# A change to a kernel

A Trainium2 kernel in raw Bass. Each change is traced through the code before it is run; then its result is given, and at the end why.

## The inputs

From the reference program:

~~~python
kernel_name = 'mk_decoder_preln_d1_seqx_r4_597c94'
~~~

The reference program's inputs, by name, type and shape:

~~~text
x: float32 [16, 256, 256]
ctx_1024: float32 [16, 256, 256]
mask_BxS2_bf0: bool [16, 256]
L0_attn_W_qk: float32 [256, 256]
L0_attn_W_v: float32 [256, 256]
L0_attn_alibi_slope: float32 [1]
L0_xattn_wq: float32 [256, 256]
L0_xattn_wk: float32 [256, 256]
L0_xattn_wv: float32 [256, 256]
L0_xattn_wfc: float32 [256, 256]
L0_ffn_w_gate: float32 [256, 8]
L0_ffn_w_gate_up: float32 [8, 256, 2048]
L0_ffn_w_down: float32 [8, 1024, 256]
~~~

## The kernel

This version passes the check below. Parts that the changes do not touch are left out, as marked.

~~~python
from contextlib import ExitStack
import numpy as np
import concourse.bass as bass
from concourse import mybir
F32 = mybir.dt.float32
F16 = mybir.dt.float16
U32 = mybir.dt.uint32
I32 = mybir.dt.int32
U8 = mybir.dt.uint8
ALU = mybir.AluOpType
ACT = mybir.ActivationFunctionType
AX = mybir.AxisListType
B, S, D = 16, 256, 256
P = 128
NT = S // P
NC = D // P
# ... lines 17 to 20 left out
SCALE = float(D) ** -0.5
# ... lines 22 to 26 left out
SLOT = 128
# ... lines 28 to 31 left out
HALF = SLOT // 2
# ... lines 33 to 46 left out
DUMMY = E * REGION
ENTRIES = DUMMY + SLOT
# ... lines 49 to 51 left out
WSCALE, RSCALE, ASCALE = 128.0, 32.0, 32.0
PSCALE, XSCALE = 128.0, 32.0
UNSCALE = 1 / (PSCALE * XSCALE)
# ... lines 55 to 58 left out
def decoder_layer(nc, x, ctx_t_in, mask, mask_t_in, w_qk, w_v, slope, wq, wk, wv, wfc, w_gate, w_gu, w_down, out):
    with ExitStack() as stack:
# ... lines 61 to 63 left out
        def ab(name, shape, dt=F32):
            return attention.enter_context(nc.sbuf_tensor(name, shape, dt))
# ... lines 66 to 71 left out
        entries = nc.dram_tensor("entries", [ENTRIES, 2], F32, kind="Internal").ap()
        normed = nc.dram_tensor("normed", [B * S + SLOT, 2 * D], F16, kind="Internal").ap()
        gu_split = nc.dram_tensor("gu_split", [E, P, 2, NC * 2 * F], F16, kind="Internal").ap()
        down_split = nc.dram_tensor("down_split", [E, P, 2, FC * D], F16, kind="Internal").ap()
# ... lines 76 to 83 left out
        mask_u8 = sb("mask_u8", [B, S], U8)
        mask_t8 = sb("mask_t8", [P, NT, B], U8)
# ... lines 86 to 91 left out
        x_res = sb("x_res", [P, B * NT, D])
# ... lines 93 to 129 left out
        count_i = sb("count_i", [1, E], I32)
        slots_i = sb("slots_i", [1, E], I32)
# ... lines 132 to 148 left out
        slot_tab = sb("slot_tab", [1, 3, NSLOT], I32)
        units_i = sb("units_i", [1, E], I32)
        odd_i = sb("odd_i", [1, E], I32)
# ... lines 152 to 156 left out
        half_id = sb("half_id", [1, 2 * MIXED])
        half_add = sb("half_add", [1, MIXED, 2])
        half_q = sb("half_q", [1, 2 * MIXED])
        half_past = sb("half_past", [1, 2 * MIXED, E])
        half_jump = sb("half_jump", [1, 2 * MIXED, E])
        half_r = sb("half_r", [1, 2 * MIXED])
        half_r1 = sb("half_r1", [1, 2 * MIXED])
        half_e = sb("half_e", [1, 2 * MIXED])
        half_ec = sb("half_ec", [1, 2 * MIXED])
        is_pair = sb("is_pair", [1, MIXED])
        pair_r = sb("pair_r", [1, MIXED, 2])
        pair_r1 = sb("pair_r1", [1, MIXED, 2])
        pair_e = sb("pair_e", [1, MIXED, 2])
        pair_r2 = sb("pair_r2", [1, MIXED, 2])
        pair_e1 = sb("pair_e1", [1, MIXED, 2])
        half_move = sb("half_move", [1, MIXED, 2])
        half_void = sb("half_void", [1, MIXED, 2])
        half_any = sb("half_any", [1, MIXED, 2])
        half_last = sb("half_last", [1, MIXED, 2])
        half_tab = sb("half_tab", [1, 3, MIXED, 2], I32)
        entry_b = sb("entry_b", [HALF, MIXED, 2])
        place_b = sb("place_b", [HALF, STREAMS], U32)
        slot_entry = sb("slot_entry", [P, NSLOT, 2])
        row_i = sb("row_i", [P, STREAMS], U32)
        place_i = sb("place_i", [P, STREAMS], U32)
        slot_gate = sb("slot_gate", [P, STREAMS])
        w_piece = ab("w_piece", [P, 2, CHUNKS, CHUNK])
# ... lines 184 to 191 stand in the diff
        ctx_h = ab("ctx_h", [P, 2, NC, S], F16)
        xn2_h = ab("xn2_h", [P, 2, NC, S], F16)
        x_in = ab("x_in", [P, 2, NT, D])
        ctx_in = ab("ctx_in", [P, 2, NC, S])
# ... lines 196 to 220 stand in the diff
        xn3_h = ab("xn3_h", [P, 2, NT, 2 * D], F16)
        xn3_t = ab("xn3_t", [P, NT, 2 * NC, P], F16)
        attention.close()
        wgu_sb, wd_sb = [], []
        for j in range(STREAMS):
            wgu_sb.append(sb(f"wgu_sb{j}", [P, 2, NC * 2 * F], F16))
            wd_sb.append(sb(f"wd_sb{j}", [P, 2, FC * D], F16))
        rows = sb("rows", [P, STREAMS, 2 * D], F16)
        GAP = 2720
        sb("under_wfc", [P, GAP], U8)
        rows_t = sb("rows_t", [P, STREAMS, 2 * NC, SLOT], F16)
        silu_g = sb("silu_g", [P, 2, 2 * SLOT])
        act_t = sb("act_t", [P, 2, 2 * SLOT])
        act_hi = sb("act_hi", [P, FP, 2 * SLOT], F16)
        act_lo = sb("act_lo", [P, FP, 2 * SLOT], F16)
        y_sb = sb("y_sb", [P, STREAMS, D])
        second = x_res[:].rearrange("p t d -> p (t d)").bitcast(F16)
        wgu_b = [second[:, 0:2 * NC * 2 * F].rearrange("p (a n) -> p a n", a=2)]
        wd_b = [second[:, 2 * NC * 2 * F:2 * (NC * 2 * F + FC * D)].rearrange("p (a n) -> p a n", a=2)]
        for i in range(1, 3):
            wgu_b.append(sb(f"wgu_b{i}", [P, 2, NC * 2 * F], F16)[:])
        wd_b.append(sb("wd_b1", [P, 2, FC * D], F16)[:])
        wd_b.append(second[:, 2 * (NC * 2 * F + FC * D):].rearrange("p (a n) -> p a n", a=2))
        def second_of(m):
            return m % 3
        s_ring = [bank(f"s_ring{i}") for i in range(2)]
        t_ring = [bank(f"t_ring{i}") for i in range(2)]
        pv = bank("pv")
        front = [bank(f"front{i}") for i in range(2)]
        tail = bank("tail")
        gu_ring = front + t_ring
        def bank_a(n):
            return t_ring[0] if isinstance(n, int) and n == 1 else front[0]
        def bank_b(n):
            return t_ring[1] if isinstance(n, int) and n == 1 else front[1]
        def bank_v(n):
            return pv if isinstance(n, int) and n < 2 else front[0]
        down_banks = [s_ring[0], pv]
# ... lines 259 to 270 left out
        xnt_ps, xnt_sb, xnt_lo, q1_ps, q1_sb, v1_ps, v1_sb = map(
            sem, "xnt_ps xnt_sb xnt_lo q1_ps q1_sb v1_ps v1_sb".split())
        sc_ps, s1_step, nmax1_sb, p1_sb, rsum1_sb = map(sem, "sc_ps s1_step nmax1_sb p1_sb rsum1_sb".split())
        p1t_ps, p1t_sb, at_ps, x1_sb = map(sem, "p1t_ps p1t_sb at_ps x1_sb".split())
        xn2t_ps, xn2t_sb, xn2t_lo, ctxt_sb, ctxt_lo = map(sem, "xn2t_ps xn2t_sb xn2t_lo ctxt_sb ctxt_lo".split())
# ... lines 276 to 281 left out
        st_ps, exp_sb, pv_ps, o_sb = map(sem, "st_ps exp_sb pv_ps o_sb".split())
# ... lines 283 to 289 left out
        scattered, entry_free, normed_out = sems("scattered"), sem("entry_free"), sems("normed_out")
# ... lines 291 to 317 left out
        def _(sp):
# ... lines 319 to 398 left out
            def k_rows(half, at, p):
                for r in range(2):
                    o = at + HD * r
                    sp.dma_start(k_stack[o:o + HD, p, r], half[64 * r:64 * r + 64].rearrange("p c q -> p (c q)")
                                 ).then_inc(k_stacked[p], 16)
            def q_rows(half, at, p):
                sp.dma_start(q_stack[at:at + Q_ROWS, p], half[:].rearrange("p c q -> p (c q)")).then_inc(q_stacked[p], 16)
# ... lines 406 to 499 left out
                             ).then_inc(second_in[i], 16)
                if m >= 3:
                    sp.wait_ge(down_ps, MIX + m - 3 + 1)
                sp.dma_start(wd_b[i], down_split[bass.ds(e, 1)].rearrange("e p a n -> p (e a) n"), cond=real
                             ).then_inc(second_in[i], 16)
            def transpose_rows(j, g):
                sp.wait_ge(rows_in[j], 16 * g + 16)
                sp.sem_inc(sp_passed, 1)
                sp.dma_start_transpose(rows_t[:, j], rows[:, j]).then_inc(rows_t_in[j], 16)
            def first_entries():
                sp.wait_ge(table_sb, 1)
                sp.wait_ge(scattered[1], 64 * (EARLY_TOKENS // 2) + 16)
                sp.wait_ge(scattered[0], 64 * (EARLY_TOKENS - EARLY_TOKENS // 2))
                entries_at(0, 0)
            def next_entries(j):
                sp.wait_ge(row_sb, STREAMS)
                entries_at(STREAMS + j, j)
            def fronts_done():
                sp.wait_ge(x1_sb, B)
                sp.wait_ge(xn2t_lo, B)
                sp.wait_ge(ctxt_lo, B)
                sp.wait_ge(v2_ps, B)
                sp.wait_ge(qlo_sb, B)
                for p in range(2):
                    sp.wait_ge(k_stacked[p], 16 * K_STACKS * (B // 2))
                    sp.wait_ge(q_stacked[p], 16 * Q_STACKS * (B // 2))
            def load_first(j):
                if j < 2:
# ... lines 528 to 533 stand in the diff
            def first_rows(j):
                sp.wait_ge(exp_sb, 16 * (B - 1))
                transpose_rows(j, 0)
            def reload_gate_up(s, j):
                e, new = expert(s + STREAMS), other(s + STREAMS)
                sp.wait_ge(gu_ps, FP * s + FP)
                load_gate_up(e, j, new)
            def reload_rows(s, j, g):
                sp.wait_ge(gu_ps, FP * s + FP)
                transpose_rows(j, g + 1)
            def reload_down(s, j):
                e, new = expert(s + STREAMS), other(s + STREAMS)
                sp.wait_ge(down_ps, s + 1)
                load_down(e, j, new)
            def entries_ahead(s, j):
                sp.wait_ge(row_sb, s + STREAMS + 1)
                entries_at(s + 2 * STREAMS, j)
            def ending():
                first_entries()
                entries_at(2, 2)
                entries_at(1, 1)
                load_first(0)
                entries_at(3, 3)
                transpose_normed(B - 3, 1)
                first_rows(0)
                load_first(1)
                load_first_down(0)
                load_first(2)
# ... lines 562 to 628 left out
            for p in range(2):
                sp.wait_ge(scattered[p], 64 * (B // 2) + (16 if p == 1 else 0))
# ... lines 631 to 648 left out
        def _(pool):
# ... lines 650 to 675 left out
            nc.gpsimd.iota(fill_i[:], pattern=[[1, ENTRIES // P]], base=0, channel_multiplier=ENTRIES // P
# ... lines 677 to 698 left out
            nc.gpsimd.affine_select(out=ident[:], in_=ident[:], compare_op=ALU.not_equal, fill=1.0, base=0,
                                    pattern=[[-1, P]], channel_multiplier=1).then_inc(pool_const, 1)
            nc.gpsimd.affine_select(out=tri[:], in_=tri[:], compare_op=ALU.is_gt, fill=0.0, base=0,
                                    pattern=[[1, P]], channel_multiplier=-1).then_inc(pool_const, 1)
            def alibi_select():
                pool.wait_ge(alibi_set, 1)
                nc.gpsimd.affine_select(out=alibi[:, 0:P], in_=alibi[:, 0:P], compare_op=ALU.is_ge, fill=NEG, base=0,
                                        pattern=[[-1, P]], channel_multiplier=1).then_inc(alibi_masked, 1)
                nc.gpsimd.affine_select(out=alibi[:, P:P + S], in_=alibi[:, P:P + S], compare_op=ALU.is_ge, fill=NEG,
# ... lines 708 to 711 left out
            def scatter_part(p, i):
                nc.gpsimd.indirect_dma_start(
                    out=entries, out_offset=bass.IndirectOffsetOnAxis(ap=pos_i[:, p, i:i + 1], axis=0),
                    in_=entry[:, p, i], in_offset=None).then_inc(scattered[p], 16)
            def scatter_first(c, p, u):
                pool.wait_ge(scattered[1 - p], 64 * u + (FILL if p == 0 else 0))
# ... lines 718 to 731 left out
            def ctx_rest(n):
                rest(ctx_t, ctx_h, ctxt_sb, ctxt_lo, n)
            def xn2_rest(n):
                rest(xn2_t, xn2_h, xn2t_sb, xn2t_lo, n)
            def out_rest(c):
                rest(o_nt, o_nh, ont_sb, ont_lo, c)
            def xn3_rest(c, p):
                pool.wait_ge(xn3_hi, c + 1)
                nc.gpsimd.tensor_tensor(xn3_h[:, p, :, D:2 * D], xn3[:], xn3_h[:, p, :, 0:D], ALU.subtract
# ... lines 741 to 777 left out
            def fill_entries():
                pool.wait_ge(fill_step, 3)
                nc.gpsimd.dma_start(entries.rearrange("(p j) w -> p j w", p=P), fill[:]).then_inc(scattered[1], FILL)
# ... lines 781 to 821 left out
            def scatter_halves(s, j, g):
                pool.wait_ge((y0_sb, y1_sb)[j % 2], 2 * g + j // 2 + 1)
                for h, places in enumerate((place_i, place_b)):
                    half = slice(HALF * h, HALF * h + HALF)
                    pool.wait_ge(y_out, scattered_by(s - 1) + 16 * h)
                    nc.gpsimd.indirect_dma_start(
                        out=out, out_offset=bass.IndirectOffsetOnAxis(ap=places[0:HALF, j:j + 1], axis=0),
                        in_=y_sb[half, j], in_offset=None, compute_op=ALU.add).then_inc(y_out, 16)
# ... lines 830 to 904 left out
            with pool.Fori(2, GROUPS - 2) as g:
                for j in range(STREAMS):
                    gather(STREAMS * g + STREAMS + j, j, g + 1)
                    scatter_results(STREAMS * g + j, j, g)
            for s in range(MIX, MIX + MIXED):
                gather(s + STREAMS, s % STREAMS, s // STREAMS + 1)
                scatter_halves(s, s % STREAMS, s // STREAMS)
            for s in range(FULL, NSLOT):
                scatter_results(s, s % STREAMS, s // STREAMS)
            pool.wait_ge(y_out, 16 * (NSLOT + MIXED))
        @block.scalar
        def _(act):
            def copy(to, frm):
                return nc.scalar.activation(to, frm, ACT.Copy)
            def as_chunks(bank_):
                return bank_[:].rearrange("p (c n) -> p c n", c=NC)
            act.wait_ge(ones_set, 1)
            for p in range(2):
                nc.scalar.activation(k_stack[:, p].rearrange("p r j q -> p (r j q)").bitcast(F32),
                                     ones[:, 0:1].to_broadcast([P, HJ * S]), ACT.Copy, scale=0.0).then_inc(k_zeroed, 1)
            def weight_hi(i):
                act.wait_ge(raw_loaded[i], 16)
                nc.scalar.activation(w_split[:, i, HI], w_raw[:, i], ACT.Copy, scale=PSCALE).then_inc(w_hi, 1)
            weight_hi(WQK)
            def f_xnt(n):
                act.wait_ge(xnt_ps, n + 1)
                nc.scalar.activation(xn_t[:], as_chunks(bank_a(n)), ACT.Copy, scale=XSCALE)
# ... lines 932 to 941 stand in the diff
                nc.scalar.activation(p1[:, P:P + S], s1[:, P:P + S], ACT.Exp, bias=nmax1[:, 1:2],
                                     accum_out=sum1[:, 1:2]).then_inc(p1_sb, 1)
            def f_probs_t(n):
                act.wait_ge(p1t_ps, n + 1)
# ... lines 946 to 957 stand in the diff
                act.wait_ge(q_ps, n + 1)
                if not isinstance(n, int) or n > 0:
                    act.wait_ge(q_stacked[q], 16 * Q_STACKS * u)
                nc.scalar.activation(q_hi[:], as_chunks(bank_b(n)), ACT.Copy, scale=HSCALE * UNSCALE).then_inc(qhi_sb, 1)
            def f_k(n, q, u):
                act.wait_ge(k_ps, n + 1)
                if not isinstance(n, int) or n > 0:
                    act.wait_ge(k_stacked[q], 16 * K_STACKS * u)
                nc.scalar.activation(k_hi[:], as_chunks(bank_b(n)), ACT.Copy, scale=UNSCALE).then_inc(khi_sb, 1)
            def f_v2(n, p):
                act.wait_ge(v2_ps, n + 1)
                if not isinstance(n, int) or n >= 2:
                    act.wait_ge(pv_ps, 8 * n - 8)
                nc.scalar.activation(v_aug[:, p, :, :, 0:HD], bank_v(n)[:].rearrange("p (t h d) -> p t h d", t=NT, h=H),
                                     ACT.Copy, scale=UNSCALE).then_inc(v2_sb, 1)
            def h_max(s):
                act.wait_ge(nmt_ps, s + 1)
# ... lines 975 to 990 stand in the diff
                nc.scalar.activation(o_nh[:, HI], as_chunks(tail), ACT.Copy, scale=XSCALE).then_inc(ont_sb, 1)
            def t_xn3(c, p, u):
                act.wait_ge(ln3_done, c + 1)
                act.wait_ge(normed_out[p], 16 * u + 16)
                act.wait_ge(xn3t_in, 16 * c + 16)
                act.sem_inc(act_passed, 1)
                copy(xn3_h[:, p, :, 0:D], xn3[:]).then_inc(xn3_hi, 1)
            def t_gate(c):
                act.wait_ge(logits_sb, c + 1)
                nc.scalar.activation(gexp[:], logits[:], ACT.Exp, scale=1 / (RSCALE * PSCALE)).then_inc(gexp_sb, 1)
            def split_hi(k, i, p, u):
                act.wait_ge(piece_in[p], 16 * CHUNKS * u)
                if isinstance(k, int) and k == 0:
                    act.wait_ge(w_lo, 2 * i + 2)
                elif i == 0:
                    act.wait_ge(piece_split, CHUNKS * k)
                    act.wait_ge(piece_out, 16 * CHUNKS * k)
                nc.scalar.activation(w_halves[:, i, 0], w_piece[:, p, i], ACT.Copy, scale=WSCALE)
                nc.scalar.activation(w_scaled[:, i], w_piece[:, p, i], ACT.Copy, scale=WSCALE).then_inc(piece_hi, 1)
            def iteration(b, p, h, c, t, s, f, n):
                if f:
                    f_xnt(b + 2)
                    f_ctxt(b + 2, p, h + 1)
                    split_hi(b + 2, 0, p, h + 2)
                    f_q1(b + 2)
                if c:
                    t_ont(b - 1)
                if f:
                    f_k(b + 2, 1 - p, h + p + 1)
                if t:
                    h_exp(b, 0, 0)
                    h_exp(b, 0, 1)
                if f:
                    split_hi(b + 2, 1, p, h + 2)
                if t:
                    h_exp(b, 1, 0)
                    h_exp(b, 1, 1)
                if f:
                    f_probs(b + 2)
                    f_v1(b + 2)
                if t:
                    h_exp(b, 2, 0)
                    h_exp(b, 2, 1)
                if f:
                    f_probs_t(b + 2)
                if t:
                    h_exp(b, 3, 0)
                    h_exp(b, 3, 1)
                if c:
                    t_xn3(b - 1, 1 - p, h + p - 1)
                if t:
                    h_out(b, p, 0)
                if f:
                    split_hi(b + 2, 2, p, h + 2)
                if t:
                    h_exp(b, 4, 0)
                    h_exp(b, 4, 1)
                    h_out(b, p, 1)
                    h_exp(b, 5, 0)
                    h_exp(b, 5, 1)
                    h_exp(b, 6, 0)
                    h_exp(b, 6, 1)
                    h_out(b, p, 2)
                if c:
                    t_gate(b - 1)
                if f:
                    f_xn2t(b + 2)
                if t:
                    h_exp(b, 7, 0)
                    h_exp(b, 7, 1)
                    h_out(b, p, 3)
                if f:
                    f_v2(b + 2, p)
                if s:
                    h_max(b + 1)
                if f:
                    f_q(b + 2, 1 - p, h + p + 1)
            def gate_hi():
                act.wait_ge(gate_loaded, 16)
# ... lines 1070 to 1075 stand in the diff
                f_xnt(0)
                weight_hi(2)
                weight_hi(3)
                weight_hi(4)
                f_q1(0)
                f_k(0, 1, 0)
                weight_hi(5)
                gate_hi()
                f_xnt(1)
                f_probs(0)
                f_v1(0)
                f_v2(0, 0)
                f_probs_t(0)
                f_ctxt(1, 1, 0)
                split_hi(0, 0, 0, 1)
                split_hi(0, 1, 0, 1)
                f_q1(1)
                split_hi(0, 2, 0, 1)
                f_k(1, 0, 1)
                f_xn2t(0)
                f_probs(1)
                f_v1(1)
                f_probs_t(1)
                f_q(0, 1, 0)
                f_v2(1, 1)
                split_hi(1, 0, 1, 1)
                split_hi(1, 1, 1, 1)
                split_hi(1, 2, 1, 1)
# ... lines 1104 to 1108 left out
            def act_round(s, f):
# ... lines 1110 to 1115 left out
                copy(act_hi[:, f], act_t[:, f % 2]).then_inc(ahi_sb, 1)
            def result(s, j):
                act.wait_ge(down_ps, s + 1)
                act.wait_ge(place_sb, s + 1)
                if not isinstance(s, int) or s >= STREAMS:
                    act.wait_ge(y_out, scattered_by(s - STREAMS))
                nc.scalar.activation(y_sb[:, j], down_banks[j % 2][:, 0:D], ACT.Copy, scale=slot_gate[:, j:j + 1]
                                     ).then_inc(y0_sb, 1)
            def gate_silu(s, f):
                act.wait_ge(gu_ps, FP * s + f + 1)
                if not isinstance(s, int) or s > 0 or f >= 2:
                    act.wait_ge(act_sb, FP * s + f - 1)
                nc.scalar.activation(silu_g[:, f % 2], gu_ring[f][:, 0:2 * SLOT], ACT.Silu,
                                     scale=1 / (WSCALE * RSCALE)).then_inc(silu_sb, 1)
            def slot(s, j):
                for f in range(FP):
                    gate_silu(s, f)
                    if f >= 1:
                        act_round(s, f - 1)
                    if f == 2 and j % 2 == 1:
                        result(s - 1, j - 1)
                act_round(s, FP - 1)
            def put_max():
                act.wait_ge(nmt_sb, B)
                nc.scalar.dma_start(q_stack[MAX_ROW:MAX_ROW + 2, 1], nmax_t[:]).then_inc(max_stacked[1], 16)
            def ending():
                h_exp(B - 2, 0, 0)
                h_exp(B - 2, 0, 1)
                h_exp(B - 2, 1, 0)
                h_exp(B - 2, 1, 1)
                t_ont(B - 3)
                h_exp(B - 2, 2, 0)
                h_exp(B - 2, 2, 1)
                h_exp(B - 2, 3, 0)
                h_out(B - 2, 0, 0)
                h_exp(B - 2, 3, 1)
                h_exp(B - 2, 4, 0)
                h_exp(B - 2, 4, 1)
                h_out(B - 2, 0, 1)
                h_exp(B - 2, 5, 0)
                h_exp(B - 2, 5, 1)
                t_xn3(B - 3, 1, B // 2 - 2)
                h_exp(B - 2, 6, 0)
                h_out(B - 2, 0, 2)
                h_exp(B - 2, 6, 1)
                h_exp(B - 2, 7, 0)
                h_exp(B - 2, 7, 1)
                h_out(B - 2, 0, 3)
                h_max(B - 1)
                put_max()
                t_gate(B - 3)
                h_exp(B - 1, 0, 0)
                h_exp(B - 1, 0, 1)
                h_exp(B - 1, 1, 0)
                h_exp(B - 1, 1, 1)
                h_exp(B - 1, 2, 0)
                h_out(B - 1, 1, 0)
                t_ont(B - 2)
                h_exp(B - 1, 2, 1)
                h_exp(B - 1, 3, 0)
                h_exp(B - 1, 3, 1)
                h_exp(B - 1, 4, 0)
                h_exp(B - 1, 4, 1)
                h_exp(B - 1, 5, 0)
                h_out(B - 1, 1, 1)
                h_exp(B - 1, 5, 1)
                t_xn3(B - 2, 0, B // 2 - 1)
                h_exp(B - 1, 6, 0)
                h_out(B - 1, 1, 2)
                h_exp(B - 1, 6, 1)
                h_exp(B - 1, 7, 0)
                h_exp(B - 1, 7, 1)
                h_out(B - 1, 1, 3)
                t_gate(B - 2)
                gate_silu(0, 0)
                gate_silu(0, 1)
                act_round(0, 0)
                gate_silu(0, 2)
                gate_silu(0, 3)
                act_round(0, 1)
                act_round(0, 2)
                gate_silu(1, 0)
                gate_silu(1, 1)
                act_round(0, 3)
                act_round(1, 0)
                gate_silu(1, 2)
                gate_silu(1, 3)
                act_round(1, 1)
                act_round(1, 2)
                result(0, 0)
                gate_silu(2, 0)
                gate_silu(2, 1)
                t_ont(B - 1)
                act_round(1, 3)
                gate_silu(2, 2)
                act_round(2, 0)
                act_round(2, 1)
                act_round(2, 2)
                gate_silu(2, 3)
                gate_silu(3, 0)
                gate_silu(3, 1)
                act_round(2, 3)
                t_xn3(B - 1, 1, B // 2 - 1)
# ... lines 1219 to 1267 left out
        def _(vec):
# ... lines 1269 to 1271 left out
                    o = nc.vector.bn_stats(st[:, t], src[:, t])
                o.then_inc(step, 1)
            def aggregate(k, st, mo, step):
                vec.wait_ge(step, LN_STEPS * k + 1)
                vec.sem_inc(vec_passed, 1)
                for t in range(NT):
                    o = nc.vector.bn_aggr(mo[:, t], st[:, t])
                o.then_inc(step, 1)
            def variance(k, mo, ve, step, var):
                vec.wait_ge(step, LN_STEPS * k + 2)
                nc.vector.tensor_scalar(ve, mo[:, :, 1], EPS_LN, None, ALU.add).then_inc(var, 1)
            def normalise(src, dst, k, mo, rs, rst, done):
                vec.wait_ge(rst, k + 1)
                for t in range(NT):
                    o = nc.vector.tensor_scalar(dst[:, t], src[:, t], mo[:, t, 0:1], rs[:, t:t + 1],
                                                ALU.subtract, ALU.mult)
                o.then_inc(done, 1)
            def residual(m):
                return x_res[:, bass.ds(m * NT, NT)]
            def f_stats1(n, p, u):
                vec.wait_ge(x_loaded[p], 16 * u + 16)
                if not isinstance(n, int) or n > 0:
                    vec.wait_ge(ln1_done, n)
                stats_of(x_in[:, p], stats, ln1_step)
            def f_aggr1(n):
                aggregate(n, stats, moments[:, 0], ln1_step)
            def f_var1(n):
# ... lines 1299 to 1304 stand in the diff
                                               ).then_inc(s1_step, 1)
            def f_row_max(n):
                vec.wait_ge(s1_step, n + 1)
                nc.vector.tensor_reduce(nmax1[:, 0:1], s1[:, 0:P], AX.X, ALU.max, negate=True)
                nc.vector.tensor_reduce(nmax1[:, 1:2], s1[:, P:P + S], AX.X, ALU.max, negate=True
                                        ).then_inc(nmax1_sb, 1)
            def f_sums(n):
                vec.wait_ge(p1_sb, n + 1)
                nc.vector.reciprocal(rsum1[:], sum1[:]).then_inc(rsum1_sb, 1)
            def f_attn(n, p):
                vec.wait_ge(at_ps, n + 1)
                vec.wait_ge(rsum1_sb, n + 1)
                for t in range(NT):
                    o = nc.vector.scalar_tensor_tensor(
                        x_res[:, bass.ds(n * NT + t, 1)].rearrange("p a d -> p (a d)"),
                        bank_b(n)[:, t * D:(t + 1) * D], rsum1[:, t:t + 1], x_in[:, p, t], ALU.mult, ALU.add)
                o.then_inc(x1_sb, 1)
            def f_stats2(n):
                vec.wait_ge(x1_sb, n + 1)
                stats_of(residual(n), stats2, ln2_step)
            def f_aggr2(n):
                aggregate(n, stats2, moments[:, 1], ln2_step)
            def f_var2(n):
                variance(n, moments[:, 1], var_eps[:, 1], ln2_step, ln2_var)
            def f_norm2(n):
                normalise(residual(n), xn2, n, moments[:, 1], rstd[:, 1], ln2_rstd, ln2_done)
            def f_q(n):
                vec.wait_ge(qhi_sb, n + 1)
                nc.vector.scalar_tensor_tensor(q_lo[:], bank_b(n)[:].rearrange("p (c n) -> p c n", c=NC),
                                               HSCALE * UNSCALE, q_hi[:], ALU.mult, ALU.subtract).then_inc(qlo_sb, 1)
            def f_k(n):
                vec.wait_ge(khi_sb, n + 1)
                nc.vector.scalar_tensor_tensor(k_lo[:], bank_b(n)[:].rearrange("p (c n) -> p c n", c=NC), UNSCALE,
# ... lines 1338 to 1364 left out
            def t_add(c):
                vec.wait_ge(fc_ps, c + 1)
                nc.vector.scalar_tensor_tensor(residual(c), tail[:].rearrange("p (t d) -> p t d", t=NT), UNSCALE,
# ... lines 1368 to 1609 left out
            def fill_rows():
                vec.wait_ge(pool_const, 21)
                nc.vector.tensor_copy(next_row[:], region0[:])
                nc.vector.memset(fill[:], 0.0).then_inc(fill_step, 1)
                nc.vector.tensor_scalar(fill_i[:], fill_i[:], SLOT - 1, None, ALU.bitwise_and).then_inc(fill_step, 1)
                vec.wait_ge(fill_step, 2)
                nc.vector.tensor_scalar(fill[:, :, ROW], fill_i[:], float(B * S), None, ALU.add
# ... lines 1617 to 1804 left out
            def result(s, j):
# ... lines 1806 to 1809 left out
                nc.vector.tensor_scalar(y_sb[:, j], down_banks[j % 2][:, 0:D], slot_gate[:, j:j + 1], None, ALU.mult
# ... lines 1811 to 1830 left out
            def ending():
# ... lines 1832 to 1921 left out
                t_recip(B - 1, 1, pv)
                act_rest(1, 1)
                gate_mult(1, 2)
                t_divide(B - 1, 1, pv)
# ... lines 1926 to 2032 left out
        def _(pe):
# ... lines 2034 to 2047 left out
            def project(bank_, src, w, t, products, start=False, stop=False):
                for i, (a, r) in enumerate(products):
                    for c in range(NC):
                        o = nc.tensor.matmul(bank_[:, t * D:(t + 1) * D], src[:, r, c, t * P:(t + 1) * P],
# ... lines 2052 to 2073 left out
            def f_k(n):
# ... lines 2075 to 2080 left out
                project_t(bank_b(n), WK, ctx_h, 0, OF_HI, start=True)
            def f_k_rest(n):
                pe.wait_ge(ctxt_lo, n + 1)
                project_t(bank_b(n), WK, ctx_h, 0, OF_LO, stop=True)
                project_t(bank_b(n), WK, ctx_h, 1, OF_HI + OF_LO, start=True, stop=True).then_inc(k_ps, 1)
            def f_scores(n):
                pe.wait_ge(q1_sb, n + 1)
                for q0, k1, to in ((0, P, 0), (P, S, P)):
                    for c in range(NC):
                        o = nc.tensor.matmul(bank_a(n)[:, to:to + k1], q1_t[:, c, q0:q0 + P], xn_t[:, c, 0:k1],
                                             start=(c == 0), stop=(c == NC - 1))
                o.then_inc(sc_ps, 1)
            def f_v1(n):
                weights(n, WV1)
                pe.wait_ge(klo_sb, n + 1)
                for t in range(NT):
                    o = project(bank_b(n), xn_h, WV1, t, OF_HI + OF_LO, start=True, stop=True)
# ... lines 2098 to 2103 left out
            def f_attn(n):
                pe.wait_ge(p1t_sb, n + 1)
                pe.wait_ge(v1_sb, n + 1)
                nc.tensor.matmul(bank_b(n)[:, 0:D], p1_t[:, 0], v1[:, 0], start=True, stop=True)
                nc.tensor.matmul(bank_b(n)[:, D:2 * D], p1_t[:, 1], v1[:, 0], start=True, stop=False)
                nc.tensor.matmul(bank_b(n)[:, D:2 * D], p1_t[:, 2], v1[:, 1], start=False, stop=True
                                 ).then_inc(at_ps, 1)
# ... lines 2111 to 2113 left out
            def f_q(n):
                weights(n, WQ)
                pe.wait_ge(xn2t_sb, n + 1)
                project_t(bank_b(n), WQ, xn2_h, 0, OF_HI, start=True)
            def f_q_rest(n):
                pe.wait_ge(xn2t_lo, n + 1)
                project_t(bank_b(n), WQ, xn2_h, 0, OF_LO, stop=True)
                project_t(bank_b(n), WQ, xn2_h, 1, OF_HI + OF_LO, start=True, stop=True).then_inc(q_ps, 1)
# ... lines 2122 to 2141 left out
                        pe.wait_ge(on_sb, 2 * s - 3)
                    elif n == 0 and s > 0:
                        pe.wait_ge(nmt_sb, s)
                    elif n == 1 and (later or s > 1):
                        pe.wait_ge(on_sb, 2 * s - 2)
                    for r in range(2):
                        o = nc.tensor.matmul(s_ring[n % 2][:, r * S:(r + 1) * S],
                                             q_stack[:, p, j, qt * P:(qt + 1) * P], k_stack[:, p, r, j],
                                             start=True, stop=True)
                    o.then_inc(s_ps, 1)
            def h_max(s):
                pe.wait_ge(smax, 16 * s + 16)
                for qt in range(NT):
                    o = transpose(s_ring[0][0:H, qt * P:(qt + 1) * P], nmax[:, qt].rearrange("p r j -> p (r j)"))
                o.then_inc(nmt_ps, 1)
            def h_scores_t(b, p, g, r):
                jp, kt = g // 2, g % 2
                if g >= 1:
                    pe.wait_ge(exp_sb, 16 * b + 2 * g + r - 1)
                elif r == 1 and isinstance(b, int) and b == 0:
                    pe.wait_ge(qlo_sb, 2)
                for jj in range(2):
                    o = nc.tensor.matmul(t_ring[r][:, jj * S:(jj + 1) * S],
                                         k_stack[:, p, r, 2 * jp + jj, kt * P:(kt + 1) * P],
                                         q_stack[:, p, 2 * jp + jj], start=True, stop=True)
                o.then_inc(st_ps, 1)
            def h_values(b, p, g):
                jp, kt = g // 2, g % 2
# ... lines 2170 to 2183 stand in the diff
                if not isinstance(c, int) or c < B - 3:
                    if qt == 0:
                        pe.wait_ge(nmt_sb, c + 2)
                elif c == B - 2:
                    pe.wait_ge(v2_sb, B)
                elif c > 0:
                    pe.wait_ge(rank_sb, c)
                for jp in range(HJ // 2):
                    o = transpose(bank_[:, jp * P:(jp + 1) * P], o_t[:, p, jp, qt * P:(qt + 1) * P])
                o.then_inc(oq_ps, 1)
            def t_queries(c, p, second):
                t_half(c, p, 0, tail)
                t_half(c, p, 1, second)
            def t_ont(c):
                if not isinstance(c, int) or c > 0:
                    pe.wait_ge(rank_sb, c)
                pe.wait_ge(on_sb, 2 * c + 2)
                transpose_tiles(tail, o_n).then_inc(ont_ps, 1)
            def t_fc(c):
                pe.wait_ge(ont_sb, c + 1)
                project(tail, o_nh, WFC, 0, OF_HI, start=True)
            def t_fc_rest(c):
                pe.wait_ge(ont_lo, c + 1)
                project(tail, o_nh, WFC, 0, OF_LO, stop=True)
                project(tail, o_nh, WFC, 1, OF_HI + OF_LO, start=True, stop=True).then_inc(fc_ps, 1)
            def t_gate(c):
                pe.wait_ge(xn3t_in, 16 * c + 48)
                products = [(r, w, k) for r, w in ((HI, HI), (LO, HI), (HI, LO)) for k in range(NC)]
                for t in range(NT):
                    for i, (r, w, k) in enumerate(products):
# ... lines 2214 to 2359 left out
            def gate_up(s, j, f):
# ... lines 2361 to 2372 left out
                for part in range(4):
                    half, tile_ = part // 2, 2 * f + part % 2
                    if mixed:
                        for h, w_ in enumerate((wgu_sb[j], wgu_b[second_of(s - MIX)])):
                            to = part * SLOT + h * HALF
                            for i, (c, w, r) in enumerate(products):
                                at = c * 2 * F + half * F + tile_ * P
# ... lines 2380 to 2383 left out
                    for i, (c, w, r) in enumerate(products):
                        at = c * 2 * F + half * F + tile_ * P
# ... lines 2386 to 2388 left out
            def down(s, j, g, f):
# ... lines 2390 to 2400 left out
                if mixed:
                    for k in range(2):
                        for i, (a, w) in enumerate(products):
                            tile_ = 2 * f + k
                            for h, w_ in enumerate((wd_sb[j], wd_b[second_of(s - MIX)])):
                                at = k * SLOT + h * HALF
                                o = nc.tensor.matmul(down_banks[j % 2][HALF * h:HALF * h + HALF, 0:D], a[:, f, at:at + HALF],
                                                     w_[:, w, tile_ * D:(tile_ + 1) * D], start=(tile_ == 0 and i == 0),
# ... lines 2409 to 2411 left out
                for k in range(2):
                    for i, (a, w) in enumerate(products):
                        tile_ = 2 * f + k
                        o = nc.tensor.matmul(down_banks[j % 2][:, 0:D], a[:, f, k * SLOT:(k + 1) * SLOT],
                                             wd_sb[j][:, w, tile_ * D:(tile_ + 1) * D], start=(tile_ == 0 and i == 0),
# ... lines 2417 to 2433 left out
            def ending():
# ... lines 2435 to 2524 left out
                t_half(B - 1, 1, 1, pv)
# ... lines 2526 to 2589 left out
def kernel(x, ctx_1024, mask_BxS2_bf0, L0_attn_W_qk, L0_attn_W_v, L0_attn_alibi_slope, L0_xattn_wq, L0_xattn_wk,
# ... lines 2591 to 2593 left out
    def by_head(w):
        return w.T.reshape(D, 2, HJ // 2, 2, HD).transpose(0, 3, 1, 4, 2).reshape(D, D)
# ... lines 2596 to 2603 left out
    out = nc.dram_tensor("out", (B * S + SLOT, D), F32, kind="ExternalOutput").ap()
    decoder_layer(nc, **aps, out=out)
    r = run_bass_kernel_spmd(nc, [{f"in_{k}": v for k, v in given.items()}], core_ids=[0])
    return r.results[0]["out"][:B * S].reshape(B, S, D)
~~~

## The check

Each version is built for the chip and then run in the instruction-level simulator with its race detector on. The run must end, and the outputs must be finite and agree with the reference within bounds. A version can fail by a data race, a semaphore race, a deadlock, NaN or inf, wrong values, a read of memory that it has not written, or a refusal by the build. The simulator fills memory that was never written with NaN and refuses most reads of bytes that still belong to an earlier tile.

## Change 1, to the kernel above

~~~diff
--- before.py
+++ after.py
@@ -184,8 +184,6 @@
         w_scaled = ab("w_scaled", [P, CHUNKS, CHUNK])
         w_halves = ab("w_halves", [P, CHUNKS, 2, CHUNK], F16)
         w_raw = w_scaled[:].rearrange("p i c -> p (i c)")[:, 0:6 * NC * D].rearrange("p (i c n) -> p i c n", i=6, c=NC)
-        fill_i = ab("fill_i", [P, ENTRIES // P], I32)
-        fill = ab("fill", [P, ENTRIES // P, 2])
         alibi = ab("alibi", [P, P + S])
         row_const = ab("row_const", [H, 3, S], F16)
         xn_h = ab("xn_h", [P, 2, NC, S], F16)
@@ -196,25 +194,31 @@
         xn = ab("xn", [P, NT, D])
         xn_t = ab("xn_t", [P, NC, S])
         q1_t = ab("q1_t", [P, NC, S])
-        v1 = ab("v1", [P, NT, D])
+        v1 = q1_t[:].rearrange("p c n -> p (c n)").rearrange("p (t d) -> p t d", t=NT)
         s1 = ab("s1", [P, P + S])
         p1 = ab("p1", [P, P + S])
-        p1_t = ab("p1_t", [P, 3, P])
+        p1_t = s1[:].rearrange("p (k q) -> p k q", k=3)
         xn2 = ab("xn2", [P, NT, D])
         xn2_t = ab("xn2_t", [P, NC, S])
-        ctx_t = ab("ctx_t", [P, NC, S])
+        ctx_t = xn2_t
         q_hi = ab("q_hi", [P, NC, S], F16)
         q_lo = ab("q_lo", [P, NC, S], F16)
         k_hi = ab("k_hi", [P, NC, S], F16)
         k_lo = ab("k_lo", [P, NC, S], F16)
+        ab("before_probs", [P, 672], U8)
+        probs_odd = ab("probs_odd", [P, 2, 2, 2, S])
         w_split = ab("w_split", [P, 6, 2, NC, D], F16)
         Q_ROWS, MASK_ROW, MAX_ROW = 2 * HD, 6 * HD, 6 * HD + 1
         k_stack = ab("k_stack", [P, 2, 2, HJ, S], F16)
         q_stack = ab("q_stack", [P, 2, HJ, S], F16)
         v_aug = ab("v_aug", [P, 2, NT, H, 32])
-        probs_t = ab("probs_t", [P, 2, 2, 2, S])
+        probs_even = ab("probs_even", [P, 2, 2, 2, S])
+        probs_t = (probs_even, probs_odd)
         o_nh = ab("o_nh", [P, 2, NC, S], F16)
         o_t = ab("o_t", [P, 2, HJ // 2, S])
+        rows_of_fill = o_t[:].rearrange("p a j q -> p (a j q)")
+        fill = rows_of_fill[:, 0:2 * (ENTRIES // P)].rearrange("p (j w) -> p j w", w=2)
+        fill_i = rows_of_fill[:, 2 * (ENTRIES // P):3 * (ENTRIES // P)].bitcast(I32)
         o_n = ab("o_n", [P, NT, D])
         o_nt = ab("o_nt", [P, NC, S])
         xn3 = o_n
@@ -528,6 +532,8 @@
                     sp.wait_ge(piece_out, 16 * CHUNKS * B)
                 else:
                     fronts_done()
+                if j == 3:
+                    sp.wait_ge(pv_ps, 8 * B)
                 load_gate_up(expert(j), j)
             def load_first_down(j):
                 load_down(expert(j), j)
@@ -932,10 +938,13 @@
                 nc.scalar.activation(xn_h[:, HI], as_chunks(bank_a(n)), ACT.Copy, scale=XSCALE).then_inc(xnt_sb, 1)
             def f_q1(n):
                 act.wait_ge(q1_ps, n + 1)
+                if not isinstance(n, int) or n > 0:
+                    act.wait_ge(at_ps, n)
                 nc.scalar.activation(q1_t[:], as_chunks(bank_a(n)), ACT.Copy, scale=UNSCALE).then_inc(q1_sb, 1)
             def f_v1(n):
                 act.wait_ge(v1_ps, n + 1)
-                nc.scalar.activation(v1[:], as_chunks(bank_b(n)), ACT.Copy, scale=UNSCALE).then_inc(v1_sb, 1)
+                act.wait_ge(sc_ps, n + 1)
+                nc.scalar.activation(v1, as_chunks(bank_b(n)), ACT.Copy, scale=UNSCALE).then_inc(v1_sb, 1)
             def f_probs(n):
                 act.wait_ge(nmax1_sb, n + 1)
                 nc.scalar.activation(p1[:, 0:P], s1[:, 0:P], ACT.Exp, bias=nmax1[:, 0:1], accum_out=sum1[:, 0:1])
@@ -946,12 +955,18 @@
                 copy(p1_t[:], bank_a(n)[:, 0:3 * P].rearrange("p (b q) -> p b q", b=3)).then_inc(p1t_sb, 1)
             def f_xn2t(n):
                 act.wait_ge(xn2t_ps, n + 1)
+                if isinstance(n, int) and n < 2:
+                    act.wait_ge(ctxt_lo, 2)
+                else:
+                    act.wait_ge(ctxt_lo, n + 1)
                 nc.scalar.activation(xn2_t[:], as_chunks(bank_a(n)), ACT.Copy, scale=XSCALE)
                 nc.scalar.activation(xn2_h[:, HI], as_chunks(bank_a(n)), ACT.Copy, scale=XSCALE).then_inc(xn2t_sb, 1)
             def f_ctxt(n, p, u):
                 act.wait_ge(ctx_loaded[p], 16 * u + 16)
                 if not isinstance(n, int) or n > 0:
                     act.wait_ge(v2_ps, n)
+                if not isinstance(n, int) or n > 1:
+                    act.wait_ge(xn2t_lo, n)
                 nc.scalar.activation(ctx_t[:], ctx_in[:, p], ACT.Copy, scale=XSCALE)
                 nc.scalar.activation(ctx_h[:, HI], ctx_in[:, p], ACT.Copy, scale=XSCALE).then_inc(ctxt_sb, 1)
             def f_q(n, q, u):
@@ -975,16 +990,16 @@
                 nc.scalar.activation(nmax_t[:], s_ring[0][0:H, 0:S], ACT.Copy, scale=MAX_Q).then_inc(nmt_sb, 1)
             def h_exp(b, g, r):
                 act.wait_ge(st_ps, 16 * b + 2 * g + r + 1)
-                if r == 0 and (not isinstance(b, int) or b > 0 or g >= 2):
-                    act.wait_ge(pv_ps, 8 * b + g - 1)
+                if r == 0 and (not isinstance(b, int) or b > 0 or g >= 4):
+                    act.wait_ge(pv_ps, 8 * b + g - 3)
                 elif r == 0 and g == 0:
                     act.wait_ge(mask_set, 1)
                 act.sem_inc(act_passed, 1)
-                nc.scalar.activation(probs_t[:, g % 2, r], t_ring[r][:].rearrange("p (j q) -> p j q", j=2),
+                nc.scalar.activation(probs_t[g // 2 % 2][:, g % 2, r], t_ring[r][:].rearrange("p (j q) -> p j q", j=2),
                                      ACT.Exp, bias=mask_bias[:, g % 2, bass.ds(b, 1)]).then_inc(exp_sb, 1)
             def h_out(b, p, jp):
                 act.wait_ge(pv_ps, 8 * b + 2 * jp + 2)
-                copy(o_t[:, p, jp], pv[:, 0:S]).then_inc(o_sb, 1)
+                copy(o_t[:, p, jp], pv[:, jp % 2 * S:jp % 2 * S + S]).then_inc(o_sb, 1)
             def t_ont(c):
                 act.wait_ge(ont_ps, c + 1)
                 nc.scalar.activation(o_nt[:], as_chunks(tail), ACT.Copy, scale=XSCALE)
@@ -1070,6 +1085,7 @@
                 nc.scalar.activation(wg_split[:, HI], wg_sb[:], ACT.Copy, scale=PSCALE).then_inc(w_hi, 1)
             def pads_ready():
                 act.wait_ge(pads_out, 32)
+                act.wait_ge(scattered[1], 16)
             def first_fronts():
                 f_ctxt(0, 0, 0)
                 weight_hi(1)
@@ -1299,6 +1315,8 @@
                 variance(n, moments[:, 0], var_eps[:, 0], ln1_step, ln1_var)
             def f_scores(n):
                 vec.wait_ge(sc_ps, n + 1)
+                if not isinstance(n, int) or n > 0:
+                    vec.wait_ge(at_ps, n)
                 if isinstance(n, int) and n == 0:
                     vec.wait_ge(alibi_masked, 2)
                 nc.vector.scalar_tensor_tensor(s1[:], bank_a(n)[:, 0:P + S], SCALE / XSCALE, alibi[:], ALU.mult, ALU.add
@@ -2170,14 +2188,14 @@
                 pe.wait_ge(exp_sb, 16 * b + 2 * g + 2)
                 if g == 0:
                     pe.wait_ge(v2_sb, b + 1)
-                if kt == 0 and (not isinstance(b, int) or b > 0 or jp >= 1):
-                    pe.wait_ge(o_sb, 4 * b + jp)
+                if kt == 0 and (not isinstance(b, int) or b > 0 or jp >= 2):
+                    pe.wait_ge(o_sb, 4 * b + jp - 1)
                 for r in range(2):
                     for jj in range(2):
                         q = 32 * (2 * r + jj)
-                        o = nc.tensor.matmul(pv[q:q + 32, 0:S],
+                        o = nc.tensor.matmul(pv[q:q + 32, jp % 2 * S:jp % 2 * S + S],
                                              v_aug[:, p, kt, HJ * r + 2 * jp + jj],
-                                             probs_t[:, g % 2, r, jj], start=(kt == 0), stop=(kt == 1))
+                                             probs_t[jp % 2][:, g % 2, r, jj], start=(kt == 0), stop=(kt == 1))
                 o.then_inc(pv_ps, 1)
             def t_half(c, p, qt, bank_):
                 pe.wait_ge(o_sb, 4 * c + 4)
~~~

### Trace

1. Hunks in order.
- H1: `fill_i`, `fill` lose their own tensors.
- H2: `v1` views `q1_t`; `p1_t` views `s1`; `ctx_t` is `xn2_t`; new `before_probs`, `probs_odd`, `probs_even`; `fill`, `fill_i` view `o_t`.
- H3: `load_first(3)` waits `pv_ps >= 128`.
- H4: scalar `f_q1` waits `at_ps`; `f_v1` waits `sc_ps`.
- H5: `f_xn2t` waits `ctxt_lo`; `f_ctxt` waits `xn2t_lo`.
- H6: `h_exp` uses four probability slots with a looser `pv_ps` wait; `h_out` reads `pv` at column `jp % 2 * S`.
- H7: `pads_ready` waits `scattered[1] >= 16`.
- H8: vector `f_scores` waits `at_ps`.
- H9: `h_values` writes `pv` at column `jp % 2 * S`, with a looser `o_sb` wait.

2. `v1` on `q1_t`. Both hold 512 fp32 per partition. Does `f_v1(n)` overwrite what PE `f_scores(n)` reads? `act.wait_ge(sc_ps, n + 1)` closes that. Does `f_q1(n)` overwrite `v1` of n-1 before PE `f_attn(n-1)` reads it? `at_ps >= n` closes that. In `first_fronts`, `f_q1(1)` waits `at_ps >= 1` after `f_v1(0)` and `f_probs_t(0)` were issued, so the scalar side has no cycle. The PE order of `f_attn(0)` is left out.

3. `p1_t` on `s1`, 384 columns each. `f_probs_t(n)` writes after `p1t_ps >= n + 1`. The PE transposes of `p1` behind that count are left out; their input comes from the Exp reads of `s1` ending in `p1_sb`. The vector `tensor_reduce` reads precede `nmax1_sb`, which `f_probs` waits for. The next write of `s1` waits `at_ps >= n`, after PE has read `p1_t`. For n = 1 this needs `f_attn(0)`, whose scalar inputs do not depend on `f_scores(1)`. No fault is shown.

4. `ctx_t` as `xn2_t`. The scalar order is `f_ctxt(0)`, `f_ctxt(1)`, `f_xn2t(0)`, then `f_xn2t(1)` in omitted lines. `f_xn2t(0)` and `f_xn2t(1)` wait `ctxt_lo >= 2`, so pool has read both contexts. `f_ctxt(n)` for n > 1 waits `xn2t_lo >= n`, the pool read of n-1. `f_xn2t(1)` against the pool read of n = 0 is the old hazard. The pool order of `ctx_rest(1)` and `xn2_rest(0)` is left out: if `xn2_rest(0)` came first, `ctxt_lo >= 2` would hang.

5. `fill` on `o_t`. The first `h_out` write must follow the fill DMA's read. `fill_entries` increments `scattered[1]` by `FILL`, and the final wait `64 * (B // 2) + 16` gives FILL = 16. Can a scatter meet 16 instead? `scatter_first` for p = 0 waits `scattered[1] >= 64u + FILL`, and for p = 1, u = 0 waits only `scattered[0] >= 0`. Scatters carry gate results, which come after `h_out` writes, and those come after this wait if `pads_ready` precedes them. The call site and the value of `ENTRIES` are left out.

6. Probability slots. Step g writes `probs_t[g // 2 % 2][:, g % 2]`, a ring of four: g = 0..3 use even0, even1, odd0, odd1. `h_values(b, g)` raises `pv_ps` to 8b + g + 1. The slot of g was last read at g - 4, count 8b + g - 3, which is the new wait. For b = 0, g = 4 it is 1; for b = 1, g = 0 it is 5, step (0, 4), even0; for b = 15, g = 7 it is 124, step (15, 3), odd1. The r = 1 write follows the same wait on the same queue. The reader's index `jp % 2` equals `g // 2 % 2`, so the ring agrees.

7. Space after `attention.close()`. `probs_odd` is 8 KiB, placed under later tensors, and H3 guards `load_gate_up(.., 3)` with all `h_values` done. The 672-byte pad sets the overlap, but the addresses cannot be formed from the printed lines. The same holds for the space total.

8. Accumulation in `pv`. The bank has 512 fp32 columns; even jp uses 0:256, odd jp 256:512. The Trainium skill, PSUM — Partial Sum Buffer, states that a first matmul clears the written-bits of the whole bank on its quadrants and leaves the data. Group jp has kt = 0 and kt = 1 in consecutive steps g, and group jp + 1 starts only afterwards. No open group loses its bits, and finished data survives. The values are sound.

9. Address reuse in `pv`. `h_out(b, jp)` raises `o_sb` to 4b + jp + 1. The old wait, 4b + jp, meant that `h_out(jp - 1)` had completed. The new wait, 4b + jp - 1, covers only `h_out(jp - 2)`. That is the reader of the same columns: b = 0, jp = 2 waits 1; b = 15, jp = 3 waits 62, `h_out(15, 1)`. By address this closes.

10. Bank reuse in `pv`. Can `h_out(jp - 1)` read one half while PE writes the other? Run b = 0, jp = 1 on the order of `iteration`.
- `h_values(0, g=2)` waits `exp_sb >= 6`, met by `h_exp(0, 2, 1)`. It has no `o_sb` wait now, since `jp >= 2` is false. It writes columns 256:512 at q = 0, 32, 64, 96, all four quadrants.
- `h_out(0, p, 0)` waits `pv_ps >= 2` only, and reads `pv[:, 0:256]` on all partitions.
- Between them the scalar queue has `h_exp(0, 3, 0)` and `h_exp(0, 3, 1)`. Their `pv_ps` wait is skipped for g < 4. They wait `st_ps >= 7` and `>= 8`, from `h_scores_t(0, 3, r)`, which needs `exp_sb >= 5` and `>= 6`.
- `h_values(0, g=3)` waits `exp_sb >= 8`, met by `h_exp(0, 3, 1)`, and has kt = 1, so no `o_sb` wait. `h_out(0, p, 0)` is issued after that same Exp.

Whatever the omitted PE order of scores and values, step g = 3 is decisive. It must follow `h_exp(0, 3, 1)`, and `h_out(0, p, 0)` follows it too. The copy waits for `pv_ps >= 2`, not 4, and the matmuls wait for no `o_sb` count. Neither side waits for the other. Under the old wait, g = 2 needed `o_sb >= 1`, which ordered them.

11. Is a different column range enough? The Trainium skill, PSUM — Partial Sum Buffer, states that two engines on one bank and quadrant collide even at disjoint columns, and that guards go by bank and quadrant, not by address. Here a PE write and a ScalarE read share bank `pv` on all four quadrants. A middle trip repeats it: b = 7, g = 3 runs under `o_sb >= 28`, while `h_out(7, p, 0)` produces 29. In `ending`, `h_out(B - 2, 0, 0)` follows `h_exp(B - 2, 3, 0)` and is unordered with g = 3 as well.

12. Tail users of `pv`. `t_half` waits `o_sb >= 4c + 4`, all four copies, and `down_banks` use is unchanged. Nothing new arises in the printed lines.

13. Weighing. Steps 2, 3, 6, 8 and 9 close on printed waits; steps 4, 5 and 7 rest partly on omitted lines and show no fault. Step 10 shows a missing order on every schedule, first in b = 0: `h_out(0, p, 0)` reads bank `pv` while `h_values` writes its other half. The forecast is a data race, as a PSUM bank conflict on `pv`.

Verdict before the run: it fails with a data race (chance of passing: 17 in 100).

### Result

The version failed with a data race.

~~~text
PsumBankConflict: PSUM bank conflict (core 0): PE WRITE(pv) and the earlier Activation READ(pv) both use PSUM bank 4, partitions 0-31, and nothing orders them: the earlier instruction is Activation instruction #73 and engine PE is only synchronized with Activation instructions through #71.
Prior Instruction I-4879 : ACT Activation wait:S[pv_ps]>=2 out=[dt.float32@o_t_set:[[2048, 128], [1, 256]]] in=[dt.float32@pv_set:[[512, 128], [1, 256]], 0, 1, 0] func=ActivationFunctionType.Copy  update:S[o_sb]++1
Current Instruction I-9218 :  PE Matmult wait:S[exp_sb]>=6 out=[dt.float32@pv_set+256:[[512, 32], [1, 256]]] in=[dt.float32@probs_odd_set:[[2048, 128], [1, 256]], dt.float32@v_aug_set+64:[[2048, 128], [1, 32]]] start_tensor_calc=True stop_tensor_calc=False tile_size=(128, 32) tile_position=(0, 0) 
~~~

## Trying a fix

Step 10 found it. The write at `pv` +256 under `exp_sb` >= 6 is `h_values` at b = 0, g = 2; Activation #73, under `pv_ps` >= 2, is `h_out(0, p, 0)`, while PE knows only #71. The loosened `o_sb` wait must cover the preceding copy again.

~~~diff
--- before.py
+++ after.py
@@ -2189,6 +2189,6 @@
                 if g == 0:
                     pe.wait_ge(v2_sb, b + 1)
-                if kt == 0 and (not isinstance(b, int) or b > 0 or jp >= 2):
-                    pe.wait_ge(o_sb, 4 * b + jp - 1)
+                if kt == 0 and (not isinstance(b, int) or b > 0 or jp >= 1):
+                    pe.wait_ge(o_sb, 4 * b + jp)
                 for r in range(2):
                     for jj in range(2):
~~~

Each group of `h_values` now starts after the previous `h_out` has released the bank: `o_sb` >= 1 for b = 0, jp = 1, and 4b across trips. The passing kernel used these counts with the same scalar order, and the changed `h_exp` wait is looser, so a new cycle is unlikely. The four probability slots stay. The remaining risk is a hidden fault in the moved tensors, whose addresses and some users are left out. Chance of passing: 83 in 100.

The patched version passed the check.

The pass confirms that the restored `o_sb` wait orders the bank's users in the simulator; the patched version was not run on a chip. The patch cures the fault with the order that the bank needs. It gives up the overlap of one group's copy with the next group's matmuls; the column halves and four probability slots stay. No run tested the other hunks alone, and the forecast rightly left the moved tensors' addresses open.

## Why change 1 failed

The deciding rule is in the Trainium skill, PSUM — Partial Sum Buffer: two engines on one bank and quadrant collide even at disjoint columns, so guards go by bank and quadrant. Before the change, `pe.wait_ge(o_sb, 4 * b + jp)` put each group's first matmul behind the previous group's copy.

By that page, a chip would be harmed whenever the two accesses overlap: a collision error, and mostly wrong data for the reader (not run).

The trace in hindsight. Steps 10 and 11 decided it, with the right cause. Step 10 listed the reported pair, but "step g = 3 is decisive" misses it: the message names g = 2. "Whatever the omitted PE order" is too strong as well: if `h_scores_t(0, 5, 0)` goes before g = 3, its wait `exp_sb >= 9` is met by `h_exp(0, 4, 0)`, issued after the copy in `iteration`, and that orders g = 3. Step 13's "on every schedule" and step 11's middle trip at b = 7, g = 3 rest on the same claim.

Step 11 is false in "unordered with g = 3 as well". There g = 3 waits `exp_sb >= 16b + 8`, met by `h_exp(B - 2, 3, 1)`, issued after that copy, which by the message's counting covers it. Only g = 2 can be open there; the PE order that settles it is left out.

Steps 4, 5 and 7 rested on left-out lines, as did "waits only" in step 5. Steps 2 and 3 also lean on left-out PE lines, so step 13 is wrong to say that they close on printed waits. The patched version keeps the changed lines of these steps and passed, so the check found no second fault in them.

To carry over. When one PSUM bank is split into column halves and a wait is loosened to the last reader of the same columns, check that every access by one engine to either half is ordered against each access by another engine to that bank on the same quadrants, reads and writes alike, starting with the first instruction whose wait was loosened or dropped.
